# A change to a kernel

A Trainium2 kernel in raw Bass. Each change is traced through the code before it is run; then its result is given, and at the end why.

## The inputs

From the reference program:

~~~python
kernel_name = 'mk_gnn_preln_d4_gnn_r32_9c6296'
~~~

The reference program's inputs, by name, type and shape:

~~~text
x: float32 [3125, 128]
src: int32 [50000]
dst: int32 [50000]
edge_attr_16: float32 [50000, 16]
edge_attr_4: float32 [50000, 4]
edge_attr_8: float32 [50000, 8]
node_type_4: int32 [3125]
L1_gnn_W1: float32 [160, 128]
L1_gnn_b1: float32 [128]
L1_gnn_W2: float32 [128, 128]
L1_gnn_b2: float32 [128]
L2_gnn_W_l: float32 [128, 128]
L2_gnn_b_l: float32 [128]
L2_gnn_W_r: float32 [128, 128]
L2_gnn_b_r: float32 [128]
L2_gnn_att: float32 [4, 32]
L2_gnn_bias: float32 [128]
L3_gnn_W_up_s: float32 [32, 32]
L3_gnn_W_up_v: float32 [32, 32]
L3_gnn_W_r1: float32 [8, 8]
L3_gnn_W_r2: float32 [8, 128]
L3_gnn_W_dn_s: float32 [64, 64]
L3_gnn_W_dn_v: float32 [64, 32]
L3_gnn_W_sk_s: float32 [4, 32, 64]
L3_gnn_W_sk_v: float32 [4, 32, 32]
~~~

## The kernel

This version passes the check below. Parts that the changes do not touch are left out, as marked.

~~~python
from contextlib import ExitStack
import concourse.bass as bass
from concourse import mybir
F32 = mybir.dt.float32
BF16 = mybir.dt.bfloat16
I32 = mybir.dt.int32
ALU = mybir.AluOpType
ACT = mybir.ActivationFunctionType
AX = mybir.AxisListType.X
P = 128
NODES, D = 3125, 128
EDGES = 50000
NBLK = -(-NODES // P)
NPAD = NBLK * P
NT = -(-EDGES // P)
NV = NT + NBLK - 1
VB = 5
NB = NV // VB
DEPTH = 3
CHUNKS = 5
CB = NBLK // CHUNKS
PEEL = 5
LAST = ((NB - 1) % DEPTH, (NB - 1) // DEPTH)
VG = -(-NV // P)
VW = VG * P
WG = [min(P, NV - g * P) for g in range(VG)]
HEADS, C = 4, 32
N_ATTR = 16 + 4 + 8
# ... lines 29 to 31 left out
ROWS = 18 + 4 + 8
SH, RAD = 18, 22
# ... lines 34 to 36 left out
MSG = 256
SUM_SCALE = 16.0 ** -0.5 * 8.0 ** -0.5 * 64.0 ** -0.5 * 32.0 ** 0.5
OUTW = 160
SLOT = 24
PART_SUM = NPAD
ACT_GROUPS = 3
# ... lines 43 to 51 left out
HOTS = 2 * VB
RING = 3
# ... lines 54 to 59 stand in the diff
def gnn_program(nc, x, edge_ids, last_dst, edge_attrs, species, w1a, w1b, b1, w2, row_params, wlr, wup,
                wr1, wr2, wdn_a, wdn_b, wsk, out):
    ctx = ExitStack()
    with ctx:
        def sb(name, shape, dt=F32):
            return ctx.enter_context(nc.sbuf_tensor(name, shape, dt))
        def sem(name):
            return ctx.enter_context(nc.semaphore(name))
        def dram(name, shape, dt=F32):
            return nc.dram_tensor(name, shape, dt).ap()
# ... lines 70 to 76 stand in the diff
        H = HB[:, 0:NBLK * D].rearrange("p (b d) -> p b d", b=NBLK)
        HT_AT = NV * 8 + NPAD + 136
        RX = sb("RX", [P, HT_AT + 2 * NV * HEADS + 80])
        HT = (RX, HT_AT)
        SCR = sb("SCR", [P, 7680])
        AT = sb("AT", [P, ROWS, NV + 1])
        EI = sb("EI", [P, 5, VW])
        G = sb("G", [P, DEPTH, VB, D])
        OH = sb("OH", [P, DEPTH, VB, P])
# ... lines 86 to 88 left out
        src_idx = sb("src_idx", [P, NV + 1], I32)
        gather_idx = sb("gather_idx", [P, DEPTH, VB], I32)
        block_words = sb("block_words", [1, NB], I32)
        ident = sb("ident", [P, P])
        ident_b = sb("ident_b", [P, P], BF16)
# ... lines 94 to 106 left out
        tv = sb("tv", [P, 6, VG])
# ... lines 108 to 112 left out
        w1a_s, w2_s, wup_s = (sb(n, [P, D]) for n in ("w1a_s", "w2_s", "wup_s"))
        w1b_s = sb("w1b_s", [32, D])
# ... lines 115 to 121 stand in the diff
        PSF = PS[:, :, :].rearrange("p a b -> p (a b)")
        def view(t, offset, dims, parts=P, dt=None):
            t, at = t if isinstance(t, tuple) else (t, 0)
            width = 1
            for n in t.shape[1:]:
                width *= n
            return bass.AP(t, offset + at, [[width, parts]] + [list(d) for d in dims])
# ... lines 129 to 148 left out
        STEPS = []
        for i in range(LAYERS):
            order = [b for _, b, _, _ in STEPS[-RING:]] if i else list(range(NBLK - RING, NBLK))
            order += [(order[-1] + 1 + j) % NBLK for j in range(NBLK - RING)]
            for j, b in enumerate(order):
                n = len(STEPS)
                slot = STEPS[n - RING][2] if n >= RING else b % RING
# ... lines 156 to 161 left out
        XR_W = D + HEADS
# ... lines 163 to 169 left out
        MS_AT = NV * HEADS
# ... lines 171 to 204 left out
        LEFT_AT = SBH_AT + 2 * VB * NBLK
        assert LEFT_AT + 2 * VB * 16 <= DEPTH * VB * D
        def OHD(p):
# ... lines 208 to 230 stand in the diff
        C_AT = DEPTH * VB * MSG
        T_AT = C_AT + VB * C
# ... lines 233 to 236 left out
        SPECIES_AT = 0
# ... lines 238 to 240 left out
        def bc(ap_tensor, offset, dims, parts=P):
            return view(ap_tensor, offset, dims, parts)
        S = {}
        def s(name):
            if name not in S:
                S[name] = sem(name)
            return S[name]
        block = ctx.enter_context(nc.Block())
        def batches(eng, body):
            for k in range(PEEL):
                body(k, k % DEPTH, k // DEPTH)
            with eng.Fori(1, (NB - PEEL) // DEPTH + 1) as j:
                for i in range(DEPTH):
                    k0 = PEEL - DEPTH + i
                    body(DEPTH * j + k0, k0 % DEPTH, j + k0 // DEPTH)
        uses = lambda p: (NB - 1 - p) // DEPTH + 1
        def before(p, m):
            return (p - 1, m) if p else (DEPTH - 1, m - 1)
        def late(k, n):
            return not (isinstance(k, int) and k < n)
        def written(n):
            return 16 * CHUNKS * n
        def gate(eng):
# ... lines 264 to 273 stand in the diff
        passes = ["score", "conv"]
        @block.sync
        def _(sp):
            sp.dma_start(rowi[:, 0:NT], last_dst).then_inc(s("last_loaded"), 16)
            sp.wait_ge(s("x_tail_zeroed"), 1)
            sp.dma_start(X[:, 0:NBLK - 1, :], x[0:(NBLK - 1) * P, :].rearrange("(b p) d -> p b d", p=P)).then_inc(s("x_loaded"), 16)
            sp.dma_start(X[0:NODES - (NBLK - 1) * P, NBLK - 1, :], x[(NBLK - 1) * P:NODES, :]).then_inc(s("x_loaded"), 16)
            sp.wait_ge(s("blocks_turned"), 1)
# ... lines 282 to 296 stand in the diff
                    sp.wait_ge(s("table_ready"), CHUNKS * i + c + 1)
                    sp.dma_start(tables[i][c * CB * P:(c + 1) * CB * P, :].rearrange("(b p) d -> p b d", p=P),
                                 src[:, c * CB:(c + 1) * CB]).then_inc(s("table_written"), 16)
                if i == 0:
# ... lines 301 to 332 stand in the diff
                sp.wait_ge(s("result_ready"), half + 1)
                sp.dma_start(out[b0 * P:b1 * P, :].rearrange("(b p) d -> p b d", p=P), X[:, b0:b1, :]).then_inc(s("out_written"), 16)
            sp.dma_start(out[(NBLK - 1) * P:NODES, :], X[0:NODES - (NBLK - 1) * P, NBLK - 1, :]).then_inc(s("out_written"), 16)
            sp.wait_ge(s("out_written"), 48)
            sp.wait_ge(s("table_written"), written(2))
        @block.gpsimd
        def _(pool):
            pool.memset(X[:, NBLK - 1, :], 0.0).then_inc(s("x_tail_zeroed"), 1)
            pool.iota(iota_i[:], pattern=[[1, P]], base=0, channel_multiplier=0).then_inc(s("iota_made"), 1)
            pool.iota(tvi[:], pattern=[[P, VG]], base=0, channel_multiplier=1).then_inc(s("iota_made"), 1)
            pool.iota(rowi[:, NT:2 * NT], pattern=[[1, NT]], base=0, channel_multiplier=0).then_inc(s("iota_made"), 1)
            pool.memset(ident[:], 0.0).then_inc(s("ident_zeroed"), 1)
            pool.memset(ones_row[:], 1.0).then_inc(s("ones_made"), 1)
            pool.memset(AT[:, 16:18, :], 1.0).then_inc(s("ones_made"), 1)
# ... lines 347 to 353 left out
            for g in range(4):
                for j in range(TPS):
                    at = bass.IndirectOffsetOnAxis(ap=stvi[:, j, g:g + 1], axis=0)
                    pool.indirect_dma_start(sup_ids(g)[:, j], None, edge_ids, at).then_inc(s("pair_ids_in"), 16)
            pool.wait_ge(s("tiles_found"), 1)
            for g in range(VG):
                at = bass.IndirectOffsetOnAxis(ap=tvi[:, g:g + 1], axis=0)
                pool.indirect_dma_start(id_rows(g), None, edge_ids, at).then_inc(s("ids_in"), 16)
            for g in range(VG):
# ... lines 363 to 414 stand in the diff
            def norm_part(n):
                to = H_OF[0][:, :, 0:D] if n == 0 else H
# ... lines 417 to 423 left out
            def copy_idx(name, k, p, m):
                if late(k, DEPTH):
                    act.wait_ge(s(f"{name}_gathered{p}"), 16 * VB * m)
                    gate(act)
                act.copy(gather_idx[:, p, :], src_idx[:, bass.ds(VB * k, VB)]).then_inc(s(f"{name}_idx_ready"), 1)
            act.sem_inc(s("evacuated"), BANKS)
            for g in range(4):
                w = min(P, NVA + 1 - g * P)
                act.wait_ge(s("keys_turned"), g + 1)
                act.copy(KS[:, :, g * P:g * P + w], PS[:, 4 + g, :].rearrange("p (j v) -> p j v", j=4)[:, :, 0:w]).then_inc(s("keys_copied"), 1)
            for f in range(N_FILL):
                if f == ACT_FILLS:
                    norm_part(0)
                if not on_dve(f):
# ... lines 438 to 449 stand in the diff
                w = min(4, NBLK - 4 * g) * P
                act.wait_ge(s("means_turned"), g + 1)
                act.copy(view(SCR, g * 512, [[1, w]], 32), PS[0:32, g % 2, 0:w]).then_inc(s("mt_ready"), 1)
            norm_part(1)
            act.wait_ge(s("weights_loaded"), W_ALL)
# ... lines 455 to 459 left out
            for g in range(7):
# ... lines 461 to 491 stand in the diff
                act.wait_ge(s("elu_arg"), half + 1)
                act.activation(H[:, b0:b1, :], H[:, b0:b1, :], ACT.Exp).then_inc(s("elu_exp"), 1)
            norm_part(3)
            def conv(k, p, m):
# ... lines 496 to 498 left out
            def weights_and_hot(k, p):
                act.wait_ge(s("conv_weights_made"), k + 1)
                act.copy(bc(SCR, W_AT + p * VB * P, [[1, VB * P]]), bc(PS, 5 * 512, [[1, VB * P]])).then_inc(s("conv_weights"), 1)
# ... lines 502 to 509 left out
                act.activation(oh, oh, ACT.Relu, bias=1.0, scale=-1.0).then_inc(s("conv_hot"), 1)
# ... lines 511 to 526 left out
        def _(dve):
            steps = [0]
            def done(ins):
                steps[0] += 1
                ins.then_inc(s("dve_step"), 1)
                dve.wait_ge(s("dve_step"), steps[0])
            def mark(ins):
                steps[0] += 1
                ins.then_inc(s("dve_step"), 1)
                return steps[0]
            def norm(n):
# ... lines 538 to 553 left out
                rest = to[:, 4 * ACT_GROUPS:NBLK, :]
# ... lines 555 to 640 left out
            for g in range(VG):
                dve.wait_ge(s("ids_in"), 16 * VG)
# ... lines 643 to 645 left out
                st = [view(RX, (5 * g + i) * P, [[1, P]]) for i in range(5)]
                dve.tensor_copy(st[0], dr[:, 0])
                dve.tensor_scalar(view(HT, 1536, [[1, P]]).bitcast(I32), idr[:, 0:P], 7, None, ALU.arith_shift_right)
# ... lines 649 to 654 stand in the diff
                done(dve.scalar_tensor_tensor(vb, st[3], float(P - 1), va, ALU.is_le, ALU.mult))
                done(dve.scalar_tensor_tensor(vc, vb, -64.0, vc, ALU.mult, ALU.add))
# ... lines 657 to 659 left out
                dve.tensor_tensor(st[4], va, vb, ALU.mult).then_inc(s("kinds_ready"), 1)
            dve.wait_ge(s("x_loaded"), 32)
            norm(0)
            dve.wait_ge(s("fill_copied_act"), 2 * VG)
            dve.tensor_copy(src_idx[:], EI[:, 0, 0:NV + 1]).then_inc(s("idx_made"), 1)
# ... lines 665 to 672 left out
            def one_hot(dst, kind, k):
                return dve.tensor_tensor(dst, view(iota, 0, [[0, VB], [1, P]]), view(EI, kind * VW + VB * k, [[1, VB], [0, P]]), ALU.is_equal)
# ... lines 675 to 680 stand in the diff
                for j in range(TPS):
                    dve.tensor_scalar(src_hot(v, j), iota_h[:, KEYS:KEYS + P], KS[:, 2 + j, v:v + 1], None, ALU.is_equal)
# ... lines 683 to 692 left out
            def attr_batch(k):
# ... lines 694 to 697 left out
                part = lambda j: attr_parts(p)[:, :, j * 16:(j + 1) * 16]
                left = view(G, LEFT_AT + p * VB * 16, [[16, VB], [1, 16]])
                sbh = lambda dims: view(G, SBH_AT + p * VB * NBLK, dims)
                dve.tensor_copy(part(0), attrs(16))
                split = mark(dve.tensor_tensor(sbh([[NBLK, VB], [1, NBLK]]), view(iota, 0, [[0, VB], [1, NBLK]]),
# ... lines 703 to 705 left out
                split = mark(dve.tensor_tensor(left, attrs(16), part(0), ALU.subtract))
# ... lines 707 to 709 left out
                split = mark(dve.tensor_copy(part(1), left))
# ... lines 711 to 751 left out
            for g in range(7):
# ... lines 753 to 755 left out
                dve.scalar_tensor_tensor(hg, hg, 0.01, hg, ALU.mult, ALU.max).then_inc(s("hidden_ready"), 1)
# ... lines 757 to 765 left out
            for g in range(7):
                w = min(4, NBLK - 4 * g)
                dve.wait_ge(s("xl_made"), g + 1)
                dve.tensor_tensor(XL[:, 4 * g:4 * g + w, :], PS[:, 2 * (g % 3), 0:w * P].rearrange("p (b d) -> p b d", b=w),
                                  view(rows_s, 3 * D, [[0, w], [1, D]]), ALU.add).then_inc(s("xl_copied"), 1)
# ... lines 771 to 776 left out
            done(dve.scalar_tensor_tensor(H[:], H[:], 0.2, H[:], ALU.mult, ALU.max))
# ... lines 778 to 791 stand in the diff
                    done(dve.memset(begins[:, 0:VG * HEADS * P + 1], -BIG))
                inner = view(begins, g * HEADS * P + 1, [[P, HEADS], [1, P - 1]])
# ... lines 794 to 822 stand in the diff
                w = WG[g]
# ... lines 824 to 831 stand in the diff
                dve.tensor_copy(view(HT, END_AT + (0 * VG + g) * 4, [[1, 4]]), view(SCR, PRE_AT + g * 512 + P - 1, [[P, 4]]))
                dve.tensor_copy(view(HT, END_AT + (1 * VG + g) * 4, [[1, 4]]), view(SCR, SUF_AT + g * 512, [[P, 4]]))
# ... lines 834 to 857 left out
            done(dve.memset(view(HB, NV - 1, [[VW, 2], [1, VW - NV + 1]], 4), -BIG))
            dve.tensor_tensor(R(0, 1, NV - 1), A(4, 0, NV - 1), A(0, 1, NV - 1), ALU.add)
# ... lines 860 to 867 stand in the diff
                        maxima = view(SCR, PRE_AT + (g * HEADS + h) * P, [[1, P]])
# ... lines 869 to 879 left out
            dve.tensor_scalar(ES, ES, 0.0, None, ALU.min).then_inc(s("below_max"), 1)
# ... lines 881 to 897 stand in the diff
            done(dve.tensor_tensor(node_max[:], self_score[:], view(no_edges, 0, [[1, NBLK], [0, HEADS]]), ALU.mult))
            done(dve.tensor_tensor(node_max[:], node_max[:], sums8[:, :, 4:8], ALU.add))
            dve.tensor_tensor(self_prob[:], self_score[:], node_max[:], ALU.subtract).then_inc(s("self_below_max"), 1)
# ... lines 901 to 940 left out
            def where_to_add(k):
                word = dve.value_load(block_words[0:1, bass.ds(k, 1)])
                at = [dve.snap(((word >> (5 * q)) & 31) * MSG, min_val=0, max_val=(NBLK - 1) * MSG) for q in range(VB)]
# ... lines 944 to 953 left out
            def message(k, p, m):
# ... lines 955 to 958 left out
                at, adds = (ahead.pop() if ahead else where_to_add(k - 1)) if late(k, 1) else (None, None)
# ... lines 960 to 988 left out
            for b in range(NBLK):
# ... lines 990 to 996 left out
                if b in (HALVES[0][1] + 2, NBLK - 1):
                    half = int(b == NBLK - 1)
                    b0, b1 = HALVES[half]
                    at = lambda c, dims: view(SCR, b0 * OUTW + c, [[OUTW, b1 - b0]] + dims)
# ... lines 1001 to 1008 left out
        def _(pe):
# ... lines 1010 to 1032 left out
            pe.transpose(PS[0:4, 1, 0:P], tv[:, 4, :], ident[:]).then_inc(s("blocks_in_psum"), 1)
# ... lines 1034 to 1040 left out
            for f in range(N_FILL):
                g, j = FILLS[f]
                if 2 <= f < 6:
                    pe.wait_ge(s("keys_copied"), f - 1)
# ... lines 1045 to 1051 stand in the diff
                for i in range(n):
                    if j < 2:
# ... lines 1054 to 1075 left out
            def attr_sums(k):
                p = k % 2
                word = pe.value_load(block_words[0:1, k:k + 1])
# ... lines 1079 to 1085 left out
                ins.then_inc(s("attrs_summed"), 1)
            pe.wait_ge(s("evacuated"), BANKS + SUBS)
# ... lines 1088 to 1094 stand in the diff
                for c in range(NBLK):
                    ins = pe.matmul(PS[:, n % 2, 0:w], adj(slot)[:, c], H_OF[i][:, c, 0:w], start=c == 0, stop=c == NBLK - 1)
# ... lines 1097 to 1111 left out
            pe.wait_ge(s("weights_loaded"), W_ALL)
# ... lines 1113 to 1128 left out
            for g in range(7):
# ... lines 1130 to 1133 left out
                for side in range(2):
                    for b in range(min(4, NBLK - 4 * g)):
                        ins = pe.matmul(PS[:, 2 * (g % 3) + side, b * P:(b + 1) * P], HTF[:, (4 * g + b) * P:(4 * g + b + 1) * P],
# ... lines 1137 to 1172 stand in the diff
                    ins = pe.transpose(view(PS, g * 512 + h * P, [[1, P]], WG[g]), view(HT, g * P * HEADS + h, [[HEADS, WG[g]]]), ident[:])
            ins.then_inc(s("scores_turned"), 1)
# ... lines 1175 to 1185 left out
            for g in range(VG):
                for h in range(HEADS):
                    ins = pe.transpose(view(PS, g * 512 + h * P, [[1, WG[g]]]), view(SCR, PRE_AT + (g * HEADS + h) * P, [[1, P]], WG[g]), ident[0:WG[g], 0:WG[g]])
# ... lines 1189 to 1205 stand in the diff
                    pe.wait_ge(s("ht_ready"), 14 + b // 4 + 1)
                ins = pe.matmul(PS[:, b // 4, (b % 4) * P:(b % 4 + 1) * P], HTF[:, b * P:(b + 1) * P], wup_s[:], start=True, stop=True)
# ... lines 1208 to 1210 left out
            def conv(k, p, m):
                pe.wait_ge(s(f"hidden_back{p}"), 16 * (m + 1))
# ... lines 1213 to 1219 left out
            def sums(k, p):
                pe.wait_ge(s("messages_ready"), k + 1)
# ... lines 1222 to 1253 left out
def kernel(x, src, dst, edge_attr_16, edge_attr_4, edge_attr_8, node_type_4, L1_gnn_W1, L1_gnn_b1, L1_gnn_W2, L1_gnn_b2,
# ... lines 1255 to 1276 left out
    wr1 = np.zeros((8, VB, VB, 8), f32)
    wr2 = np.zeros((VB, 8, VB, P), f32)
# ... lines 1279 to 1297 left out
    handles = [nc.dram_tensor(f"in_{n}", v.shape, mybir.dt.from_np(v.dtype), kind="ExternalInput").ap() for n, v in arrays.items()]
    handles.append(nc.dram_tensor("out", (NODES, D), F32, kind="ExternalOutput").ap())
# ... lines 1300 to 1302 left out
~~~

## The check

Each version is built for the chip and then run in the instruction-level simulator with its race detector on. The run must end, and the outputs must be finite and agree with the reference within bounds. A version can fail by a data race, a semaphore race, a deadlock, NaN or inf, wrong values, a read of memory that it has not written, or a refusal by the build. The simulator fills memory that was never written with NaN and refuses most reads of bytes that still belong to an earlier tile.

## Change 1, to the kernel above

~~~diff
--- before.py
+++ after.py
@@ -54,6 +54,10 @@
 ABLK = NBLK * P
 HW = D + 4
 SA = 17
+VPG = P // 8
+RG = -(-NV // VPG)
+ROWS_RING = 5
+SPLIT = ((0, 2), (2, 11), (11, 35), (35, 59), (59, NB))
 DSLOT = 64
 assert CB * CHUNKS == NBLK
 assert NB * VB == NV and (NB - PEEL) % DEPTH == 0 and 24 <= SLOT and AB * VB == NVA
@@ -70,7 +74,9 @@
         tables = [dram(f"table{i}", [NPAD, D]) for i in range(2)]
         adjacency = dram("adjacency", [NBLK, P, ABLK])
         gathered_rows = dram("gathered_rows", [NB, P, VB * D])
-        radial_hidden = dram("radial_hidden", [NB, 8 * VB, P])
+        radial_rows = dram("radial_rows", [VG * P, 8 * P])
+        radial_hidden = dram("radial_hidden", [VPG * RG * 8, P])
+        dst_in_block = dram("dst_in_block", [VG * P * P], mybir.dt.int16)
         block_of_visit = dram("block_of_visit", [VG, P], I32)
         X = sb("X", [P, NBLK, D])
         HB = sb("HB", [P, NBLK * HW])
@@ -115,7 +121,7 @@
         b1_s = sb("b1_s", [P, 1])
         rows_s = sb("rows_s", [P, 5 * D])
         wlr_s = sb("wlr_s", [P, 2 * D])
-        wr1_s = sb("wr1_s", [8 * VB, 8 * VB])
+        wr1_s = sb("wr1_s", [P, P])
         wr2_s = sb("wr2_s", [8 * VB, VB, P])
         wdna_s, wdnb_s = sb("wdna_s", [P, 96]), sb("wdnb_s", [P, 64])
         PS = ctx.enter_context(nc.psum_tensor("PS", [P, 8, 512], F32))
@@ -208,23 +214,26 @@
             return view(G, OHD_AT + p * VB * P // 2, [[1, VB * P // 2]]).bitcast(BF16).rearrange("p (v n) -> p v n", v=VB)
         def attr_parts(p):
             return view(G, PARTS3_AT + p * VB * 24, [[1, VB * 24]]).bitcast(BF16).rearrange("p (v n) -> p v n", v=VB)
-        def OHB(p):
-            return OH[:, p].rearrange("p a b -> p (a b)").bitcast(BF16)[:, 0:VB * P].rearrange("p (a b) -> p a b", a=VB)
-        def ot_ps(p):
-            return PS[:, p, :].bitcast(BF16)[:, 0:VB * P]
-        OT_AT = 0
-        Z_AT = DEPTH * VB * P
-        L_AT = Z_AT + DEPTH * VB * D
-        RS_AT = L_AT + VB * D
-        RT_AT = RS_AT + 8 * VB
-        RH_AT = RT_AT + P
+        Z_AT = 0
+        ROWS_AT = 2 * VB * D
+        RADIAL_AT = ROWS_AT + (ROWS_RING - DEPTH) * VB * D
+        NEAR_AT = 5888
+        assert RADIAL_AT + RG * P <= 7680 and NEAR_AT + DEPTH * VB * P // 2 <= SH * (NV + 1)
+        def score_rows(i):
+            return view(G, i * VB * D, [[D, VB], [1, D]]) if i < DEPTH else view(SCR, ROWS_AT + (i - DEPTH) * VB * D, [[D, VB], [1, D]])
+        def near(i):
+            return view(AT, NEAR_AT + i * VB * P // 2, [[1, VB * P // 2]]).bitcast(mybir.dt.int16)
+        radial = view(SCR, RADIAL_AT, [[P, RG], [1, P]])
         END_AT = 2 * NV * HEADS
         PARTS = 3 * 8
         PART_AT = 0
-        OHW_AT = PART_AT + DEPTH * VB * PARTS // 2
-        REST_AT = OHW_AT + DEPTH * VB * P // 2
-        def parts(p):
-            return view(SCR, PART_AT + p * VB * PARTS // 2, [[1, VB * PARTS // 2]]).bitcast(BF16).rearrange("p (v n) -> p v n", v=VB)
+        LEFT8_AT = PART_AT + NV * PARTS // 2
+        OHW_AT = LEFT8_AT + 8 * VB * max(b - a for a, b in SPLIT)
+        SUM8_AT = OHW_AT + DEPTH * VB * P // 2
+        BACK = 5
+        assert SUM8_AT + 8 * NBLK <= 7680
+        def parts(v, n):
+            return view(SCR, PART_AT, [[1, NV * PARTS // 2]]).bitcast(BF16)[:, v * PARTS:(v + n) * PARTS].rearrange("p (v n) -> p v n", v=n)
         def OHW(p):
             return view(SCR, OHW_AT + p * VB * P // 2, [[1, VB * P // 2]]).bitcast(BF16).rearrange("p (v n) -> p v n", v=VB)
         M_AT = 0
@@ -264,10 +273,10 @@
             eng.sem_inc(s("gates_passed"))
         def load_all(eng):
             for t, a in ((w1a_s, w1a), (w1b_s, w1b), (b1_s, b1), (w2_s, w2), (wlr_s, wlr), (wup_s, wup),
-                         (wr1_s, wr1), (wr2_s, wr2), (wdna_s, wdn_a), (wdnb_s, wdn_b)):
+                         (wr2_s, wr2), (wdna_s, wdn_a), (wdnb_s, wdn_b)):
                 eng.dma_start(t[:], a).then_inc(s("weights_loaded"), 16)
             eng.dma_start(rows_s[:], row_params.partition_broadcast(P)).then_inc(s("weights_loaded"), 16)
-        W_ALL = 11 * 16
+        W_ALL = 10 * 16
         HALVES = ((0, 13), (13, NBLK))
         N16 = VG * HEADS * P
         MASK_AT, PRE_AT, SUF_AT = 0, N16 + 1, 2 * N16 + 1
@@ -282,15 +291,21 @@
             sp.dma_start(block_of_visit, vrow[:, 0:P]).then_inc(s("blocks_out"), 16)
             sp.wait_ge(s("blocks_out"), 16)
             sp.dma_start(rowi[:, 2 * NT:2 * NT + VW], block_of_visit.rearrange("g v -> (g v)").rearrange("(o n) -> o n", o=1)).then_inc(s("blocks_in"), 16)
+            for g in range(VG):
+                sp.wait_ge(s("kinds_ready"), g + 1)
+                sp.dma_start(dst_in_block[g * P * P:(g + 1) * P * P].rearrange("(p n) -> p n", p=P),
+                             view(RX, 20 * P + g * P // 2, [[1, P // 2]]).bitcast(mybir.dt.int16)).then_inc(s("near_stored"), 16)
+                sp.wait_ge(s(f"attrs_in{g % 2}"), 16 * (g // 2 + 1))
+                sp.dma_start(radial_rows[g * P:(g + 1) * P, :], view(SCR, (g % 2) * N_ATTR * P + 20 * P, [[1, 8 * P]])).then_inc(s(f"radial_rows_stored{g % 2}"), 16)
             for b in range(NBLK):
                 sp.wait_ge(s("evacuated"), BANKS + PER_BLK * (b + 1))
-                sp.dma_start(adjacency[b], view(RX, b % RING * ABLK, [[1, ABLK]])).then_inc(s(f"block_stored{b % RING}"), 16)
+                sp.dma_start(adjacency[b], view(RX, b % RING * ABLK, [[1, ABLK]])).then_inc(s(f"block_moved{b % RING}"), 16)
             for r in range(RING):
-                sp.wait_ge(s(f"block_stored{r}"), 16 * len(range(r, NBLK, RING)))
+                sp.wait_ge(s(f"block_moved{r}"), 16 * len(range(r, NBLK, RING)))
             for n, (i, b, slot, fetch) in enumerate(STEPS):
                 if fetch:
                     sp.wait_ge(s("block_summed"), n - RING + 1)
-                    sp.dma_start(view(RX, slot * ABLK, [[1, ABLK]]), adjacency[b]).then_inc(s(f"block_fetched{slot}"), 16)
+                    sp.dma_start(view(RX, slot * ABLK, [[1, ABLK]]), adjacency[b]).then_inc(s(f"block_moved{slot}"), 16)
             for i in range(2):
                 src = XL
                 for c in range(CHUNKS):
@@ -301,32 +316,37 @@
                     sp.wait_ge(s("attrs_summed"), NB)
                     sp.dma_start(view(AT, SPECIES_AT, [[1, NPAD]]).bitcast(I32), species.partition_broadcast(P)).then_inc(s("species_loaded"), 16)
                     sp.dma_start(view(AT, SKIP_AT, [[1, SPECIES * OUTW]]), wsk).then_inc(s("species_loaded"), 16)
-                    def store(k, p, m):
-                        sp.wait_ge(s(f"score_gathered{p}"), 16 * VB * (m + 1))
-                        sp.dma_start(gathered_rows[bass.ds(k, 1)].rearrange("o p n -> p (o n)"),
-                                     G[:, p].rearrange("p a b -> p (a b)")).then_inc(s(f"rows_stored{p}"), 16)
-                        sp.wait_ge(s("radial_hidden_ready"), k + 1)
-                        sp.dma_start(radial_hidden[bass.ds(k, 1)].rearrange("o p n -> p (o n)"),
-                                     bc(SCR, RH_AT + p * P, [[1, P]], 8 * VB)).then_inc(s(f"hidden_stored{p}"), 16)
-                    batches(sp, store)
-                    for p in range(DEPTH):
-                        n = uses(p)
-                        sp.wait_ge(s(f"rows_stored{p}"), 16 * n)
-                        sp.wait_ge(s(f"hidden_stored{p}"), 16 * n)
+                    sp.dma_start(radial, radial_rows.rearrange("v (a e) -> (v a) e", e=P)[0:RG * P, :].rearrange("(g p) e -> p g e", p=P)).then_inc(s("radial_loaded"), 16)
+                    sp.wait_ge(s("radial_zeroed"), 1)
+                    for j in range(VPG):
+                        sp.dma_start(wr1_s[8 * j:8 * j + 8, 8 * j:8 * j + 8], wr1[0:8, 0:8]).then_inc(s("radial_loaded"), 16)
+                    for k in range(NB + DEPTH):
+                        if k < NB:
+                            if k >= DEPTH:
+                                sp.wait_ge(s("z_hot"), k - DEPTH + 1)
+                            sp.dma_start(near(k % DEPTH), dst_in_block[k * VB * P:(k + 1) * VB * P].partition_broadcast(P)).then_inc(s(f"near_in{k % DEPTH}"), 16)
+                        if k >= DEPTH:
+                            i, m = (k - DEPTH) % ROWS_RING, (k - DEPTH) // ROWS_RING
+                            sp.wait_ge(s(f"score_gathered{i}"), 16 * VB * (m + 1))
+                            sp.dma_start(gathered_rows[k - DEPTH], score_rows(i).rearrange("p a b -> p (a b)")).then_inc(s(f"rows_stored{i}"), 16)
+                    sp.wait_ge(s("radial_hidden_ready"), RG // 2)
+                    sp.dma_start(radial_hidden.rearrange("(g p) e -> p g e", p=P), radial).then_inc(s("hidden_stored"), 16)
+                    for i in range(ROWS_RING):
+                        sp.wait_ge(s(f"rows_stored{i}"), 16 * len(range(i, NB, ROWS_RING)))
+                    sp.wait_ge(s("hidden_stored"), 16)
                     sp.wait_ge(s("probs_ready"), 1)
                     sp.wait_ge(s("maxima_placed"), 1)
-                    def load(k, p, m):
-                        if late(k, DEPTH):
-                            sp.wait_ge(s("sum_hot"), k - DEPTH + 1)
-                        sp.dma_start(view(HT, p * VB * D, [[1, VB * D]]),
-                                     gathered_rows[bass.ds(k, 1)].rearrange("o p n -> p (o n)")).then_inc(s(f"rows_back{p}"), 16)
-                    batches(sp, load)
+                    for k in range(NB):
+                        if k >= BACK:
+                            sp.wait_ge(s("sum_hot"), k - BACK + 1)
+                        sp.dma_start(view(HT, k % BACK * VB * D, [[1, VB * D]]),
+                                     gathered_rows[k]).then_inc(s(f"rows_back{k % BACK}"), 16)
                 if i == 1:
                     def load_hidden(k, p, m):
                         if late(k, DEPTH):
                             sp.wait_ge(s("conv_weights_made"), k - DEPTH + 1)
                         sp.dma_start(bc(SCR, CH_AT + p * P, [[1, P]], 8 * VB),
-                                     radial_hidden[bass.ds(k, 1)].rearrange("o p n -> p (o n)")).then_inc(s(f"hidden_back{p}"), 16)
+                                     radial_hidden[bass.ds(k * 8 * VB, 8 * VB), :]).then_inc(s(f"hidden_back{p}"), 16)
                     batches(sp, load_hidden)
             for half, (b0, b1) in enumerate(HALVES):
                 b1 = min(b1, NBLK - 1)
@@ -363,52 +383,55 @@
                 at = bass.IndirectOffsetOnAxis(ap=tvi[:, g:g + 1], axis=0)
                 if g >= 2:
                     pool.wait_ge(s("fill_turned"), 2 * VG + 7 * (g - 1))
-                pool.indirect_dma_start(view(SCR, (g % 2) * N_ATTR * P, [[1, N_ATTR * P]]), None, edge_attrs, at).then_inc(s(f"attrs_in{g}"), 16)
+                    pool.wait_ge(s(f"radial_rows_stored{g % 2}"), 16 * (g // 2))
+                pool.indirect_dma_start(view(SCR, (g % 2) * N_ATTR * P, [[1, N_ATTR * P]]), None, edge_attrs, at).then_inc(s(f"attrs_in{g % 2}"), 16)
             def split_all():
-                pool.wait_ge(s("probs_ready"), 1)
                 pool.wait_ge(s("maxima_placed"), 1)
-                def split(k, p, m):
-                    step = [pool.snap(4 * k + i + 1) if late(k, PEEL) else 4 * k + i + 1 for i in range(4)]
-                    pm = view(RX, 8 * VB * k, [[8, VB], [1, 8]])
-                    rest = view(SCR, REST_AT + p * VB * 8, [[8, VB], [1, 8]])
-                    if late(k, DEPTH):
-                        pool.wait_ge(s("sum_done"), k - DEPTH + 1)
-                        gate(pool)
-                    pool.tensor_copy(parts(p)[:, :, 0:8], pm).then_inc(s("split_step"), 1)
-                    pool.wait_ge(s("split_step"), step[0])
-                    gate(pool)
-                    gate(pool)
-                    pool.tensor_tensor(rest, pm, parts(p)[:, :, 0:8], ALU.subtract).then_inc(s("split_step"), 1)
-                    pool.wait_ge(s("split_step"), step[1])
-                    gate(pool)
-                    pool.tensor_copy(parts(p)[:, :, 8:16], rest).then_inc(s("split_step"), 1)
-                    pool.wait_ge(s("split_step"), step[2])
-                    gate(pool)
-                    pool.tensor_tensor(rest, rest, parts(p)[:, :, 8:16], ALU.subtract).then_inc(s("split_step"), 1)
-                    pool.wait_ge(s("split_step"), step[3])
-                    gate(pool)
-                    pool.tensor_copy(parts(p)[:, :, 16:24], rest).then_inc(s("parts_made"), 1)
-                batches(pool, split)
-            for i, name in enumerate(passes):
+                for k0, k1 in SPLIT:
+                    v0, n = VB * k0, VB * (k1 - k0)
+                    pm = view(RX, 8 * v0, [[8, n], [1, 8]])
+                    left = view(SCR, LEFT8_AT, [[8, n], [1, 8]])
+                    part = lambda j: parts(v0, n)[:, :, 8 * j:8 * j + 8]
+                    done(pool.tensor_copy(part(0), pm))
+                    done(pool.tensor_tensor(left, pm, part(0), ALU.subtract))
+                    done(pool.tensor_copy(part(1), left))
+                    done(pool.tensor_tensor(left, left, part(1), ALU.subtract))
+                    done(pool.tensor_copy(part(2), left))
+                    pool.sem_inc(s("parts_made"))
+            steps = [0]
+            def done(ins):
+                steps[0] += 1
+                ins.then_inc(s("split_step"), 1)
+                pool.wait_ge(s("split_step"), steps[0])
+            pool.memset(wr1_s[:], 0.0).then_inc(s("radial_zeroed"), 1)
+            pool.wait_ge(s("idx_made"), 1)
+            pool.wait_ge(s("table_written"), written(1))
+            for k in range(NB):
+                i, m = k % ROWS_RING, k // ROWS_RING
+                if k >= ROWS_RING:
+                    pool.wait_ge(s("z_read"), k - ROWS_RING + 1)
+                    pool.wait_ge(s(f"rows_stored{i}"), 16 * m)
+                for q in range(VB):
+                    v = VB * k + q
+                    pool.indirect_dma_start(score_rows(i)[:, q], None, tables[0],
+                                            bass.IndirectOffsetOnAxis(ap=src_idx[:, v:v + 1], axis=0)).then_inc(s(f"score_gathered{i}"), 16)
+            pool.wait_ge(s("species_loaded"), 32)
+            pool.tensor_copy(view(AT, SPECIES_AT, [[1, NPAD]]), view(AT, SPECIES_AT, [[1, NPAD]]).bitcast(I32)).then_inc(s("species_ready"), 1)
+            pool.wait_ge(s("probs_ready"), 1)
+            split_all()
+            for i, name in ((1, "conv"),):
                 pool.wait_ge(s("table_written"), written(i + 1))
                 def gather(k, p, m):
                     pool.wait_ge(s(f"{name}_idx_ready"), k + 1)
                     gate(pool)
                     if late(k, DEPTH):
-                        pool.wait_ge(s({"score": "z_read", "conv": "messages_ready"}.get(name, f"{name}_rows_used")), k - DEPTH + 1)
+                        pool.wait_ge(s("messages_ready"), k - DEPTH + 1)
                         gate(pool)
-                        if name == "score":
-                            pool.wait_ge(s(f"rows_stored{p}"), 16 * m)
-                            gate(pool)
                     for q in range(VB):
                         pool.indirect_dma_start(G[:, p, q, :], None, tables[i],
                                                 bass.IndirectOffsetOnAxis(ap=gather_idx[:, p, q:q + 1], axis=0)
                                                 ).then_inc(s(f"{name}_gathered{p}"), 16)
                 batches(pool, gather)
-                if name == "score":
-                    pool.wait_ge(s("species_loaded"), 32)
-                    pool.tensor_copy(view(AT, SPECIES_AT, [[1, NPAD]]), view(AT, SPECIES_AT, [[1, NPAD]]).bitcast(I32)).then_inc(s("species_ready"), 1)
-                    split_all()
         @block.scalar
         def _(act):
             load_all(act)
@@ -438,12 +461,13 @@
                     act.wait_ge(s("fill_turned"), f + 1)
                     dst, src = fill_copy(f)
                     act.copy(dst, src).then_inc(s("fill_copied_act"), 1)
+            act.wait_ge(s("near_stored"), 16 * VG)
             for u in range(SUBS):
                 end = act.value_load(end_words[0:1, u:u + 1], min_val=1, max_val=NVA)
                 act.wait_ge(s("visit_built"), end)
                 b = u // PER_BLK
                 if u % PER_BLK == 0 and b >= RING:
-                    act.wait_ge(s(f"block_stored{b % RING}"), 16 * (b // RING))
+                    act.wait_ge(s(f"block_moved{b % RING}"), 16 * (b // RING))
                 act.copy(adj(b % RING)[:, :, u % PER_BLK * SUBW:(u % PER_BLK + 1) * SUBW],
                          PS[:, u % BANKS, 0:KEYS].rearrange("p (s d) -> p s d", d=SUBW)).then_inc(s("evacuated"), 1)
             for g in range(7):
@@ -461,31 +485,21 @@
                 w = min(4, NBLK - 4 * g)
                 act.wait_ge(s("xr_made"), g + 1)
                 act.copy(XR[:, 4 * g:4 * g + w, 0:D], PS[:, 2 * (g % 3) + 1, 0:w * P].rearrange("p (b d) -> p b d", b=w)).then_inc(s("xr_copied"), 1)
-            def score(k, p, m):
-                copy_idx("score", k, p, m)
-                if late(k, 1):
-                    act.wait_ge(s("radial_turned"), k)
-                    gate(act)
-                act.copy(bc(SCR, RS_AT, [[VB, 8], [1, VB]]), AT[:, RAD:RAD + 8, bass.ds(VB * k, VB)]).then_inc(s("radial_ready"), 1)
-                act.wait_ge(s("oh_turned"), k + 1)
-                if late(k, DEPTH):
-                    act.wait_ge(s("z_made"), k - DEPTH + 1)
-                act.copy(bc(SCR, OT_AT + p * VB * P, [[1, VB * P]]), ot_ps(p)).then_inc(s("ot_ready"), 1)
-                act.wait_ge(s("radial_turned"), k + 1)
-                act.copy(bc(SCR, RT_AT, [[1, P]], 8 * VB), PS[0:8 * VB, 7, 0:P]).then_inc(s("radial_t_ready"), 1)
-                act.wait_ge(s("hidden_pre_made"), k + 1)
-                if late(k, DEPTH):
-                    act.wait_ge(s(f"hidden_stored{p}"), 16 * m)
-                act.activation(bc(SCR, RH_AT + p * P, [[1, P]], 8 * VB), PS[0:8 * VB, 7, 256:256 + P], ACT.Silu,
-                               scale=8.0 ** -0.5).then_inc(s("radial_hidden_ready"), 1)
-            batches(act, score)
+            for k in range(NB):
+                act.wait_ge(s("z_made"), k + 1)
+                act.copy(view(HT, MS_AT + VB * HEADS * k, [[HEADS, VB], [1, HEADS]]),
+                         view(PS, k % DEPTH * 1024 + D, [[171, VB], [1, HEADS]])).then_inc(s("own_copied"), 1)
+                if 1 <= k <= RG // 2:
+                    act.wait_ge(s("hidden_pre_made"), k)
+                    act.activation(view(SCR, RADIAL_AT + (k - 1) * 256, [[1, 256]]), PS[:, 7, 256:512], ACT.Silu,
+                                   scale=8.0 ** -0.5).then_inc(s("radial_hidden_ready"), 1)
             act.wait_ge(s("below_max"), 1)
             act.activation(PM[:, :, 0:HEADS], ES, ACT.Exp).then_inc(s("probs_ready"), 1)
-            def hot_in_bf16(k, p, m):
-                act.wait_ge(s("parts_made"), k + 1)
-                act.wait_ge(s("sum_hot"), k + 1)
-                act.copy(OHW(p), OH[:, p]).then_inc(s("sum_hot_bf16"), 1)
-            batches(act, hot_in_bf16)
+            for k in range(NB):
+                act.wait_ge(s("one_hot_made"), k + 1)
+                if k >= DEPTH:
+                    act.wait_ge(s("sum_done"), k - DEPTH + 1)
+                act.copy(OHW(k % DEPTH), OH[:, k % DEPTH]).then_inc(s("sum_hot_bf16"), 1)
             act.wait_ge(s("self_below_max"), 1)
             act.activation(self_prob[:], self_prob[:], ACT.Exp).then_inc(s("self_prob_ready"), 1)
             for half, (b0, b1) in enumerate(HALVES):
@@ -649,6 +663,7 @@
                 dve.tensor_scalar(view(HT, 1664, [[1, P]]).bitcast(I32), idr[:, 0:P], 127, None, ALU.bitwise_and)
                 done(dve.tensor_scalar(st[3], dr[:, 1], tv[:, 5, g:g + 1], None, ALU.add))
                 va, vb, vc = (view(HT, 1792 + 128 * i, [[1, P]]) for i in range(3))
+                dve.tensor_copy(view(RX, 20 * P + g * P // 2, [[1, P // 2]]).bitcast(mybir.dt.int16), st[3])
                 dve.tensor_copy(st[2], view(HT, 1664, [[1, P]]).bitcast(I32))
                 dve.tensor_copy(vc, view(HT, 1536, [[1, P]]).bitcast(I32))
                 done(dve.tensor_scalar(va, st[3], 0.0, None, ALU.is_ge))
@@ -675,6 +690,8 @@
             dve.wait_ge(s("key_iota_made"), 2)
             dve.wait_ge(s("keys_copied"), 4)
             dve.wait_ge(s("fill_turned"), N_FILL)
+            for i in range(2):
+                dve.wait_ge(s(f"radial_rows_stored{i}"), 32)
             for v in range(NVA):
                 if v >= HOTS:
                     dve.wait_ge(s("visit_built"), v - HOTS + 1)
@@ -778,14 +795,11 @@
             done(dve.tensor_tensor(H[:], H[:], view(rows_s, D, [[0, NBLK], [1, D]]), ALU.mult))
             done(dve.tensor_reduce(self_score[:], H[:].rearrange("p b (h c) -> p b h c", h=HEADS), AX, ALU.add))
             dve.tensor_copy(XR[:, :, D:XR_W], self_score[:]).then_inc(s("xr_ready"), 1)
-            def score(k, p, m):
-                if late(k, DEPTH):
-                    dve.wait_ge(s("oh_turned"), k - DEPTH + 1)
-                one_hot(OHB(p), 3, k).then_inc(s("score_hot"), 1)
-                if not late(k, VG):
-                    begin(k)
-                if late(k, 2):
-                    rate(k - 2, *before(*before(p, m)))
+            def hot_by_dst(k):
+                dve.wait_ge(s(f"near_in{k % DEPTH}"), 16 * (k // DEPTH + 1))
+                if k >= DEPTH:
+                    dve.wait_ge(s("z_made"), k - DEPTH + 1)
+                dve.tensor_scalar(view(OH, k % DEPTH * VB * P, [[1, VB * P]]), near(k % DEPTH), tv[:, 0, 0:1], None, ALU.is_equal).then_inc(s("z_hot"), 1)
             def begin(g):
                 if g == 0:
                     dve.memset(view(HB, (VG - 1) * HEADS * P, [[1, HEADS * P]]), -BIG)
@@ -794,29 +808,36 @@
                 done(dve.tensor_tensor(inner, view(dst_rows, (3 * g + 1) * P + 1, [[0, HEADS], [1, P - 1]]),
                                        view(dst_rows, (3 * g + 1) * P, [[0, HEADS], [1, P - 1]]), ALU.not_equal))
                 done(dve.tensor_scalar(inner, inner, -BIG, None, ALU.mult))
-            def rate(k, p, m):
-                z_at = Z_AT + p * VB * D
-                dve.wait_ge(s(f"score_gathered{p}"), 16 * VB * (m + 1))
-                dve.wait_ge(s("z_made"), k + 1)
-                dve.tensor_scalar(view(HT, MS_AT + VB * HEADS * k, [[HEADS, VB], [1, HEADS]]),
-                                  bc(PS, 4 * 512 + D, [[256, VB], [1, HEADS]]), 0.0, None, ALU.add)
-                dve.tensor_tensor(bc(SCR, z_at, [[D, VB], [1, D]]), bc(PS, 4 * 512, [[256, VB], [1, D]]), G[:, p], ALU.add).then_inc(s("z_read"), 1)
-                dve.wait_ge(s("z_read"), k + 1)
-                zz = bc(SCR, z_at, [[1, VB * D]])
-                ll = bc(SCR, L_AT, [[1, VB * D]])
-                dve.scalar_tensor_tensor(ll, zz, 0.2, zz, ALU.mult, ALU.max).then_inc(s("leaky"), 1)
-                dve.wait_ge(s("leaky"), k + 1)
-                dve.tensor_tensor(bc(SCR, L_AT, [[D, VB], [1, D]]), bc(SCR, L_AT, [[D, VB], [1, D]]),
-                                  view(rows_s, D, [[0, VB], [1, D]]), ALU.mult).then_inc(s("weighed"), 1)
-                dve.wait_ge(s("weighed"), k + 1)
-                gate(dve)
-                dve.tensor_reduce(view(HT, VB * HEADS * k, [[1, VB * HEADS]]), bc(SCR, L_AT, [[C, VB * HEADS], [1, C]]),
-                                  AX, ALU.add).then_inc(s("scored"), 1)
-            batches(dve, score)
-            for k, buf in ((NB - 2, before(*LAST)), (NB - 1, LAST)):
-                dve.wait_ge(s("scored"), k)
-                rate(k, *buf)
+            leaky = []
+            def rate(k):
+                z = lambda j: view(SCR, Z_AT + j % 2 * VB * D, [[1, VB * D]])
+                if k < NB:
+                    i, m = k % ROWS_RING, k // ROWS_RING
+                    dve.wait_ge(s(f"score_gathered{i}"), 16 * VB * (m + 1))
+                    dve.wait_ge(s("z_made"), k + 1)
+                    dve.tensor_tensor(view(SCR, Z_AT + k % 2 * VB * D, [[D, VB], [1, D]]), view(PS, k % DEPTH * 1024, [[171, VB], [1, D]]),
+                                      score_rows(i), ALU.add).then_inc(s("z_read"), 1)
+                if k >= 1:
+                    dve.wait_ge(s("dve_step"), leaky[k - 1])
+                    rows = view(SCR, Z_AT + (k - 1) % 2 * VB * D, [[D, VB], [1, D]])
+                    weighed = mark(dve.tensor_tensor(rows, rows, view(rows_s, D, [[0, VB], [1, D]]), ALU.mult))
+                if k < NB:
+                    dve.wait_ge(s("z_read"), k + 1)
+                    leaky.append(mark(dve.scalar_tensor_tensor(z(k), z(k), 0.2, z(k), ALU.mult, ALU.max)))
+                if k >= 1:
+                    dve.wait_ge(s("dve_step"), weighed)
+                    dve.tensor_reduce(view(HT, VB * HEADS * (k - 1), [[1, VB * HEADS]]),
+                                      view(SCR, Z_AT + (k - 1) % 2 * VB * D, [[C, VB * HEADS], [1, C]]), AX, ALU.add).then_inc(s("scored"), 1)
+            for k in range(DEPTH):
+                hot_by_dst(k)
+            for k in range(NB + 1):
+                rate(k)
+                if k + DEPTH < NB:
+                    hot_by_dst(k + DEPTH)
+                if k < VG:
+                    begin(k)
             dve.wait_ge(s("scored"), NB)
+            dve.wait_ge(s("own_copied"), NB)
             flat = lambda t, at, step=1: view(t, at + (N16 - 1 if step < 0 else 0), [[step, N16]])
             dve.wait_ge(s("scores_turned"), 1)
             for g in range(VG):
@@ -824,8 +845,9 @@
                 ins = dve.tensor_tensor(view(HB, g * HEADS * P, [[P, HEADS], [1, P]], w), view(PS, g * 512, [[P, HEADS], [1, P]], w),
                                         view(invalid_neg, g * P, [[0, HEADS], [1, P]], w), ALU.add)
             done(ins)
-            for p in range(DEPTH):
-                dve.wait_ge(s(f"hidden_stored{p}"), 16 * uses(p))
+            dve.wait_ge(s("hidden_stored"), 16)
+            for i in range(DEPTH, ROWS_RING):
+                dve.wait_ge(s(f"rows_stored{i}"), 16 * len(range(i, NB, ROWS_RING)))
             dve.tensor_tensor_scan(flat(SCR, PRE_AT), flat(begins, 0), flat(HB, 0), -BIG, ALU.add, ALU.max)
             done(dve.tensor_tensor_scan(flat(SCR, SUF_AT, -1), flat(begins, 1, -1), flat(HB, 0, -1), -BIG, ALU.add, ALU.max))
             for g in range(VG):
@@ -860,8 +882,7 @@
             dve.tensor_tensor(R(1, 0, NV - 1), A(5, 1, NV - 1), A(0, 1, NV - 1), ALU.add).then_inc(s("carries_ready"), 1)
             dve.wait_ge(s("carries_turned"), 1)
             done(dve.tensor_tensor(flat(SCR, PRE_AT), flat(SCR, PRE_AT), flat(SCR, SUF_AT), ALU.max))
-            dve.tensor_copy(view(HT, END_AT, [[1, 32]]), PS[:, 4, 0:32]).then_inc(s("carries_placed"), 1)
-            dve.wait_ge(s("carries_placed"), 1)
+            done(dve.tensor_copy(view(HT, END_AT, [[1, 32]]), PS[:, 4, 0:32]))
             for side in range(2):
                 for g in range(VG):
                     for h in range(HEADS):
@@ -881,17 +902,18 @@
             dve.tensor_tensor(PM[:, :, HEADS:8], MS, view(EI, 4 * VW, [[1, NV], [0, HEADS]]), ALU.mult).then_inc(s("maxima_placed"), 1)
             dve.memset(PS[:, 0:5, :], 0.0).then_inc(s("sums_zeroed"), 1)
             dve.wait_ge(s("probs_ready"), 1)
-            def weigh(k, p, m):
-                if late(k, DEPTH):
+            for k in range(NB):
+                p = k % DEPTH
+                if k >= DEPTH:
                     dve.wait_ge(s("sum_done"), k - DEPTH + 1)
-                one_hot(OH[:, p], 3, k)
-                dve.wait_ge(s(f"rows_back{p}"), 16 * (m + 1))
+                one_hot(OH[:, p], 3, k).then_inc(s("one_hot_made"), 1)
+                dve.wait_ge(s(f"rows_back{k % BACK}"), 16 * (k // BACK + 1))
                 gg = view(G, p * VB * D, [[D, VB], [C, HEADS], [1, C]])
-                dve.tensor_tensor(gg, view(HT, p * VB * D, [[D, VB], [C, HEADS], [1, C]]), view(RX, 8 * VB * k, [[8, VB], [1, HEADS], [0, C]]), ALU.mult).then_inc(s("sum_hot"), 1)
-            batches(dve, weigh)
+                dve.tensor_tensor(gg, view(HT, k % BACK * VB * D, [[D, VB], [C, HEADS], [1, C]]),
+                                  view(RX, 8 * VB * k, [[8, VB], [1, HEADS], [0, C]]), ALU.mult).then_inc(s("sum_hot"), 1)
             dve.wait_ge(s("sum_done"), NB)
             part_sums = view(PS, PART_SUM, [[SLOT, NBLK], [8, 3], [1, 8]])
-            sums8 = view(SCR, REST_AT + DEPTH * VB * 8, [[8, NBLK], [1, 8]])
+            sums8 = view(SCR, SUM8_AT, [[8, NBLK], [1, 8]])
             done(dve.tensor_copy(sums8, part_sums[:, :, 0]))
             done(dve.tensor_tensor(sums8, sums8, part_sums[:, :, 1], ALU.add))
             done(dve.tensor_tensor(sums8, sums8, part_sums[:, :, 2], ALU.add))
@@ -1045,7 +1067,7 @@
                 if j == 0:
                     pe.wait_ge(s("kinds_ready"), g + 1)
                 if j == 2:
-                    pe.wait_ge(s(f"attrs_in{g}"), 16)
+                    pe.wait_ge(s(f"attrs_in{g % 2}"), 16 * (g // 2 + 1))
                 if f >= 6:
                     pe.wait_ge(*copies(f - 6))
                 n = 4 if j != 1 else 1
@@ -1088,7 +1110,7 @@
             pe.wait_ge(s("sage_ready"), 1)
             for n, (i, b, slot, fetch) in enumerate(STEPS):
                 if fetch:
-                    pe.wait_ge(s(f"block_fetched{slot}"), 16 * fetch)
+                    pe.wait_ge(s(f"block_moved{slot}"), 16 * (len(range(slot, NBLK, RING)) + fetch))
                 if n >= 2:
                     pe.wait_ge(s("block_updated"), NBLK * i if n == NBLK * i else n - 1)
                 w = HW if i == 0 else D
@@ -1137,36 +1159,23 @@
                                         wlr_s[:, side * P:(side + 1) * P], start=True, stop=True)
                     ins.then_inc(s("xr_made" if side else "xl_made"), 1)
             pe.wait_ge(s("xr_ready"), 1)
-            def score(k, p, m):
-                pe.wait_ge(s("score_hot"), k + 1)
-                if late(k, DEPTH):
-                    pe.wait_ge(s("ot_ready"), k - DEPTH + 1)
-                for q in range(VB):
-                    ins = pe.transpose(ot_ps(p)[:, q * P:(q + 1) * P], OHB(p)[:, q, :], ident_b[:])
-                ins.then_inc(s("oh_turned"), 1)
-                pe.wait_ge(s("radial_ready"), k + 1)
-                if late(k, 1):
-                    pe.wait_ge(s("radial_hidden_ready"), k)
-                gate(pe)
-                pe.transpose(PS[0:8 * VB, 7, 0:P], view(SCR, RS_AT, [[1, 8 * VB]]), ident[:]).then_inc(s("radial_turned"), 1)
-                if late(k, 1):
-                    add_r(k - 1, *before(p, m))
-                pe.wait_ge(s("radial_t_ready"), k + 1)
-                gate(pe)
-                pe.matmul(PS[0:8 * VB, 7, 256:256 + P], wr1_s[:], view(SCR, RT_AT, [[1, P]], 8 * VB), start=True, stop=True).then_inc(s("hidden_pre_made"), 1)
-            def add_r(k, p, m):
-                word = pe.value_load(block_words[0:1, bass.ds(k, 1)])
-                pe.wait_ge(s("ot_ready"), k + 1)
-                if late(k, 1):
-                    pe.wait_ge(s("z_read"), k)
+            for k in range(NB):
+                word = pe.value_load(block_words[0:1, k:k + 1])
+                pe.wait_ge(s("z_hot"), k + 1)
+                if k >= DEPTH:
+                    pe.wait_ge(s("z_read"), k - DEPTH + 1)
+                    pe.wait_ge(s("own_copied"), k - DEPTH + 1)
                 for q in range(VB):
                     b = (word >> (5 * q)) & 31
-                    zq = 4 * 512 + 256 * q
-                    ins = pe.matmul(view(PS, zq, [[1, XR_W]]), view(SCR, OT_AT + (p * VB + q) * P, [[1, P]]),
+                    ins = pe.matmul(view(PS, k % DEPTH * 1024 + 171 * q, [[1, XR_W]]), view(OH, (k % DEPTH * VB + q) * P, [[1, P]]),
                                     view(RX, b * XR_W, [[1, XR_W]]), start=True, stop=True)
                 ins.then_inc(s("z_made"), 1)
-            batches(pe, score)
-            add_r(NB - 1, *LAST)
+                if k < RG // 2:
+                    if k == 0:
+                        pe.wait_ge(s("radial_loaded"), 16 * (1 + VPG))
+                    else:
+                        pe.wait_ge(s("radial_hidden_ready"), k)
+                    pe.matmul(PS[:, 7, 256:512], wr1_s[:], view(SCR, RADIAL_AT + k * 256, [[1, 256]]), start=True, stop=True).then_inc(s("hidden_pre_made"), 1)
             pe.wait_ge(s("scored"), NB)
             for g in range(VG):
                 for h in range(HEADS):
@@ -1189,17 +1198,21 @@
             ins.then_inc(s("maxima_turned"), 1)
             pe.wait_ge(s("sums_zeroed"), 2)
             pe.wait_ge(s("probs_ready"), 1)
-            def weighted(k, p, m):
-                word = pe.value_load(block_words[0:1, bass.ds(k, 1)])
-                pe.wait_ge(s("sum_hot_bf16"), k + 1)
+            for k in range(NB):
+                p = k % DEPTH
+                word = pe.value_load(block_words[0:1, k:k + 1])
+                for c, (k0, _) in enumerate(SPLIT):
+                    if k == k0:
+                        pe.wait_ge(s("parts_made"), c + 1)
+                pe.wait_ge(s("sum_hot"), k + 1)
                 blocks = [(word >> (5 * q)) & 31 for q in range(VB)]
                 for q, b in enumerate(blocks):
                     pe.matmul(PSF[:, bass.ds(b * P, P)], OH[:, p, q, :], G[:, p, q, :], start=False, stop=False, skip_group_check=True)
+                pe.wait_ge(s("sum_hot_bf16"), k + 1)
                 for q, b in enumerate(blocks):
-                    ins = pe.matmul(PSF[:, bass.ds(b * SLOT + PART_SUM, PARTS)], OHW(p)[:, q], parts(p)[:, q],
+                    ins = pe.matmul(PSF[:, bass.ds(b * SLOT + PART_SUM, PARTS)], OHW(p)[:, q], parts(VB * k + q, 1)[:, 0],
                                     start=False, stop=False, skip_group_check=True)
                 ins.then_inc(s("sum_done"), 1)
-            batches(pe, weighted)
             turn_h(2)
             for b in range(NBLK):
                 if b % 4 == 0:
~~~

### Trace

1. The hunks in order.
   - Constants: VPG=16, RG=ceil(415/16)=26, ROWS_RING=5, SPLIT.
   - DRAM: `radial_rows` [512,1024], `radial_hidden` [3328,128], int16 `dst_in_block`.
   - `wr1_s` grows from [40,40] to [128,128].
   - SCR is laid out anew (Z, row ring slots 3 and 4, `radial`), and `near` buffers go into AT. The parts/LEFT8/OHW/SUM8 layout is new.
   - `load_all` loses `wr1`, and W_ALL becomes 160.
   - sync: stores of near and radial rows, one semaphore `block_moved{r}` for store and fetch, radial load, `wr1_s` block loads, row stores, row reload ring of 5.
   - gpsimd: `attrs_in{g % 2}`, `split_all`, an unrolled score gather.
   - scalar: `near_stored` wait, `own_copied`, Silu over 256 columns, OHW copies.
   - vector: int16 copy, `hot_by_dst`, `rate`, unrolled weighing.
   - tensor: z matmuls at `k % DEPTH * 1024 + 171 * q`, radial matmul in bank 7, unrolled weighted sums.
   - No hunk touches the host function `kernel`.

2. Sizes. ROWS_AT=1280, RADIAL_AT=2560, and 2560+3328=5888 ≤ 7680. NEAR_AT 5888+960=6848 ≤ 18·416=7488. LEFT8_AT=415·12=4980, OHW_AT=5940, SUM8_AT=6900, and 6900+200=7100. All asserts hold. `wr1_s` adds 352 bytes a partition. The list in `load_all` has nine tensors plus `rows_s`, so W_ALL=10·16 agrees.

3. Early stores. The int16 copy reads `st[3]` after its `done` and precedes the `kinds_ready` increment on the same engine, with `done` waits between. It fills RX 2560..2815, above the last `st` view, which ends at 2560. Could the adjacency ring overwrite it before it is stored? Scalar waits `near_stored` 64 before its first `adj` copy, so no.

4. Attribute slots. For g=2, gpsimd waits `fill_turned` 15 and `radial_rows_stored0` 16. sync g=0 supplies the latter after `attrs_in0` 16. PE has read slot 0 by fill 15. The second increment of `attrs_in0` therefore cannot meet the first wait. g=3 is alike with slot 1 and 22. DVE waits 32 on both before its visit loop, so the stores also precede the radial load through `evacuated` on sync.

5. `block_moved{r}`. All stores to slot r are waited for on sync before any fetch. PE waits 16·(stores + fetch), a total that only the fetch in question completes. Scalar waits 16·(b//RING), which stores alone meet at that time. No two increments can serve one wait.

6. Score pipeline, k=0, 1, 40, 82.
   - sync fills `near(k%3)` after `z_hot` ≥ k-2, which is `hot_by_dst(k-3)`.
   - DVE writes OH slot k%3 after `z_made` ≥ k-2, which is matmul group k-3.
   - PE takes PSUM slot k%3 after `z_read` and `own_copied` ≥ k-2.
   - Gather k takes ring slot k%5 after `z_read` ≥ k-4 and `rows_stored` 16·(k//5).
   At k=40 each of these points to earlier trips. Is there a cycle? sync at trip k+3 needs `z_hot` k+1 and gather k; gather k needs only `z_read` of k-5 and the store of k-5. None closes. At k=82 the store loop runs to 85 and stores row batch 82.

7. PSUM shapes. The offsets are 0, 171, 342, 513, 684, each with 132 columns. 342+132=474 stays in the first bank and 513..816 in the second, so no matmul crosses a bank. The radial work uses bank 7, columns 256..511, and slots reach only bank 5.

8. Scalar and vector both read the slot of batch k after `z_made` ≥ k+1: scalar columns D..D+3, vector columns 0..127. Nothing orders these two reads. The Trainium skill (PSUM) says that reads of one bank and quadrant by two engines collide on the chip. Whether the simulator's detector reports two reads of disjoint columns is not shown. This stays open as a possible B.

9. Radial handshake. At k=0 PE waits `radial_loaded` 16·17=272: one load plus 16 block loads. Matmul k (k ≥ 1) waits `radial_hidden_ready` k, which scalar gives in its trip k after `z_made` k+1, issued by PE before that wait. Matmul 12 is the last, Silu 13 runs at scalar k=13, and sync waits RG//2=13. The counts agree.

10. What does `radial` hold? `radial_rows` has a visit per row and columns a·128+e. `"v (a e) -> (v a) e"` gives row 8v+a, and `"(g p) e -> p g e"` puts it on partition 8·(v%16)+a, column group v//16. The stationary operand must therefore hold W1[a,j] at row 8i+a, column 8i+j, for i=0..15.

11. What does `wr1_s` hold? It is zeroed by gpsimd, ordered by `radial_zeroed`. Then `wr1_s[8 * j:8 * j + 8, 8 * j:8 * j + 8], wr1[0:8, 0:8]` fills each diagonal block with the first eight rows and columns of `wr1`. Is that corner the 8×8 W1? The host says `wr1 = np.zeros((8, VB, VB, 8), f32)`. The removed code fixes the row order: `act.copy(bc(SCR, RS_AT, [[VB, 8], [1, VB]]), AT[:, RAD:RAD + 8, ...])` put attribute a of visit q at a·5+q, and the transpose made that the contraction row. Output row q·8+j matches `wr2` of shape (VB, 8, VB, P). So in the passing kernel row a·5+q, column q'·8+j holds W1[a,j] only where q=q'.

12. Rows 0..7 of that matrix are (a=0, q=0..4) and (a=1, q=0..2). In columns 0..7, which are q'=0, only rows 0 and 5 are non-zero: W1[0,:] at row 0 and W1[1,:] at row 5. Rows 1,2,3,4,6,7 are zero. The new product is then r0·W1[0]+r5·W1[1] in place of the sum over eight attributes. The lines that fill `wr1` are left out, but the old operand order already determines its rows, and the diff leaves the host alone. The right corner would need rows 0,5,10,…,35. The result stays finite.

13. Where does it go? Silu of it is stored to `radial_hidden` row 8v+j, and `load_hidden` reads rows 40k..40k+39, the order `wr2` expects. The layout after W1 is sound, but the convolution weights of every edge come from wrong numbers, and they scale every message of the second pass. All conv sums are affected, far beyond rounding.

14. Remaining places. The `radial` overwrite by the scans waits `hidden_stored` and `rows_stored3/4`. The reload ring is 5·640=3200 floats in HT, after `probs_ready` and `maxima_placed`, and slot reuse waits `sum_hot` k-4. The split keeps one `done` per step, and PE waits `parts_made` c+1 at k=0, 2, 11, 35, 59. `sum_hot_bf16` follows `one_hot_made`, and OHW reuse waits `sum_done`. In `rate`, the in-place product waits `leaky[k-1]` and the reduce waits `weighed`. These close.

15. Ranking: the wrong radial weight block (steps 11 to 13) is met on every schedule and gives finite wrong outputs. The two unordered PSUM reads of step 8 are possible only if the detector counts reads. The forecast is a run to the end with values that disagree with the reference.

Verdict before the run: it gives wrong values (chance of passing: 7 in 100).

### Result

The version failed with a data race.

~~~text
PsumBankConflict: PSUM bank conflict (core 0): Activation READ(PS) and the earlier DVE READ(PS) both use PSUM bank 0, partitions 0-31, and nothing orders them: the earlier instruction is DVE instruction #3334 and engine Activation is only synchronized with DVE instructions through #3331.
Prior Instruction I-10264 : DVE TensorTensor wait:S[z_made]>=1 out=[dt.float32@SCR_set:[[7680, 128], [1, 640]]] in=[dt.float32@PS_set:[[4096, 128], [171, 5], [1, 128]], dt.float32@G_set:[[1920, 128], [1, 640]]] op=AluOpType.add  update:S[z_read]++1
Current Instruction I-4949 : ACT TensorCopy wait:S[z_made]>=1 out=[dt.float32@RX_set+8316:[[10056, 128], [1, 20]]] in=[dt.float32@PS_set+128:[[4096, 128], [171, 5], [1, 4]]]  update:S[own_copied]++1
~~~

## Trying a fix

Step 8 found it: DVE #3334 and Activation's copy both read bank 0 after `z_made` 1, Activation knowing DVE through #3331. Scalar must wait `z_read`. PE's turned scores likewise lack an `own_copied` wait, and step 12's `wr1` rows need stride `VB`; all three are mended.

~~~diff
--- before.py
+++ after.py
@@ -320,5 +320,5 @@
                     sp.wait_ge(s("radial_zeroed"), 1)
                     for j in range(VPG):
-                        sp.dma_start(wr1_s[8 * j:8 * j + 8, 8 * j:8 * j + 8], wr1[0:8, 0:8]).then_inc(s("radial_loaded"), 16)
+                        sp.dma_start(wr1_s[8 * j:8 * j + 8, 8 * j:8 * j + 8], wr1.rearrange("(a q) n -> a q n", q=VB)[:, 0, 0:8]).then_inc(s("radial_loaded"), 16)
                     for k in range(NB + DEPTH):
                         if k < NB:
@@ -488,4 +488,5 @@
             for k in range(NB):
                 act.wait_ge(s("z_made"), k + 1)
+                act.wait_ge(s("z_read"), k + 1)
                 act.copy(view(HT, MS_AT + VB * HEADS * k, [[HEADS, VB], [1, HEADS]]),
                          view(PS, k % DEPTH * 1024 + D, [[171, VB], [1, HEADS]])).then_inc(s("own_copied"), 1)
@@ -1178,4 +1179,5 @@
                     pe.matmul(PS[:, 7, 256:512], wr1_s[:], view(SCR, RADIAL_AT + k * 256, [[1, 256]]), start=True, stop=True).then_inc(s("hidden_pre_made"), 1)
             pe.wait_ge(s("scored"), NB)
+            pe.wait_ge(s("own_copied"), NB)
             for g in range(VG):
                 for h in range(HEADS):
~~~

The vector read of batch k needs nothing from scalar's trip k, so the added wait closes no cycle. PE's last wait covers batches 80 to 82, whose banks the transposes may reuse. The strided source takes rows 0, 5 to 35, the eight attributes of one visit, and keeps the 8 by 8 shape and the count of 272. What remains is a fault in later, unrun code or a layout that rests on left-out lines. Chance of passing: 77 in 100.

The patched version failed with a data race.

~~~text
RaceCondition: Single-core race (core 0)
WRITE(SCR) without proper synchronization with prior op READ(SCR) which is DVE instruction #3365, but this WRITE is only synchronized with DVE instructions through #3363.
Prior Instruction I-10416 : DVE TensorReduce wait:S[dve_step]>=516 out=[dt.float32@RX_set+6716:[[10056, 128], [1, 20]]] in=[dt.float32@SCR_set+640:[[7680, 128], [32, 20], [1, 32]]] op=AluOpType.add axis=AxisListType.X  update:S[scored]++1
Current Instruction I-10422 : DVE TensorTensor wait:S[z_made]>=6 out=[dt.float32@SCR_set+640:[[7680, 128], [1, 640]]] in=[dt.float32@PS_set+2048:[[4096, 128], [171, 5], [1, 128]], dt.float32@G_set:[[1920, 128], [1, 640]]] op=AluOpType.add  update:S[z_read]++1
~~~

### A second try, on top of the first

The run shows the first fault gone and another that it hid. I-10416 is the reduce of batch 3: `HT` starts at 6656, and 6656 + 20·3 = 6716. It reads `SCR` from 640, buffer `k % 2` = 1. I-10422 is the add of batch 5, after `z_made` 6, and writes that buffer. `rate(4)` ends with the reduce (#3365), and `rate(5)` begins with the add; DVE has waited for itself only through #3363. The waits on `leaky` and `weighed` cover earlier instructions, and `z_made` and `score_gathered` do not follow this reduce. Up to k=3 the `done` calls of `begin` hid the gap. The change's `Z_AT + k % 2 * VB * D` line set it off. The add of batch k needs `scored` ≥ k-1, which counts the reduce of batch k-2.

~~~diff
--- before.py
+++ after.py
@@ -815,4 +815,6 @@
                 if k < NB:
                     i, m = k % ROWS_RING, k // ROWS_RING
+                    if k >= 2:
+                        dve.wait_ge(s("scored"), k - 1)
                     dve.wait_ge(s(f"score_gathered{i}"), 16 * VB * (m + 1))
                     dve.wait_ge(s("z_made"), k + 1)
~~~

At batch 5 the wait is for `scored` 4, which the reduce of batch 3 supplies from `rate(4)`, already issued, so it cannot deadlock. The product and the leaky step on the same buffer follow the add and inherit the order. The next increment of `scored` is issued after the wait. The earlier repairs stay. The remaining risk lies in the scans, the split and the weighted sums, which no run has reached yet. Chance of passing: 74 in 100.

The patched version passed the check.

The pass confirms three things: scalar's PSUM read after vector's, the `scored` wait, and a `wr1` corner that gives values within bounds; the patched version was not run on a chip. No run tested the `wr1` or tensor `own_copied` hunk alone. The first try's "batches 80 to 82, whose banks the transposes may reuse" is too wide: batch 80 uses banks 4 and 5, the transposes 0 to 3. Given up is the overlap of the two reads.

## Why change 1 failed

Rule, from the Trainium skill's PSUM page: two engines may not access one PSUM bank and quadrant unordered, reads included. A wait of both readers on the producer orders neither. In the passing kernel vector did both reads itself.

A chip would be harmed when the reads overlap: the page measured ScalarE-read with VectorE-read raising the error on 20 of 20 executes, disjoint columns too, with mostly wrong data.

The second run's rule: before a compute instruction writes a buffer again, a wait or an explicit drain must cover the buffer's last read, also on the same engine. Before the change the reduce read a separate buffer, at `L_AT`. Its next overwrite waited for the next batch's `z_read`, which vector issued after that reduce.

The trace in hindsight. Step 8 found the exact pair, then left it open: "Whether the simulator's detector reports two reads of disjoint columns is not shown." The PSUM page it cites counts disjoint columns as collisions too, so the pair was a fault on the chip and only the detector's reach was open. Step 15 then ranked it as merely possible, below wrong values, although the first `z_made` releases both reads long before any output is compared.

Steps 10 to 13 appear right, and the patched version takes the rows that step 12 names. The wrong corner alone was not run, and the lines that fill `wr1` are left out: its row order is inferred from the old operand.

Step 14 closed `rate` too soon: it checked the product and the reduce, but not the add that overwrites the Z slot two batches later. The second run reported it. Step 14's "Remaining places" also passed over PE's score transposes into banks 0 to 3: they waited for `scored`, which does not cover scalar's reads of batches 81 and 82 in those banks.

To carry over. When a change moves one of two PSUM reads to another engine, check that a semaphore orders the two readers of each bank and quadrant, even for disjoint columns; a shared wait on the producer orders neither after the other. When a change merges or shortens a ring of buffers, check that each overwrite waits for the slot's last read, on the same engine too.
